# A change to a kernel

A Trainium2 kernel in raw Bass. Each change is traced through the code before it is run; then its result is given, and at the end why.

## The inputs

From the reference program:

~~~python
kernel_name = 'mk_adj_resnorm_d1_adj_r2_959adb'
_drawn_inputs = setup_inputs
def setup_inputs(seed: int=0):
    np.random.seed(seed)
    _w = jnp.asarray
    def _rec_inputs():
        import jax
        import jax.numpy as jnp
        _gk = jax.random.key(seed)
        x = -0.0002928 + 1 * jax.random.normal(jax.random.fold_in(_gk, 1), (8, 1024, 128), jnp.float32)
        _a = jax.random.bernoulli(jax.random.fold_in(_gk, 2), 0.015625, (8, 1024, 1024))
        adj = _a.astype(jnp.int32)
        return (x, adj)
    x, adj = _rec_inputs()
    def _L0_gnn_setup():
        import jax, jax.numpy as jnp
        import numpy as np
        LEAKY_SLOPE = 0.2
        NEG_INF = -9000000000000000.0
        def _edge_scores(h, a_k):
            e = jnp.einsum('bid,bjd->bij', h * a_k[:, 0], h)
            return jax.nn.leaky_relu(e, negative_slope=LEAKY_SLOPE)
        key = jax.random.key(seed)
        k1, k2, k3, k4, k5, k6 = jax.random.split(key, 6)
        B, N, D = (32, 256, 128)
        hidden = jax.random.normal(k1, (B, N, D), dtype=jnp.float32)
        adj = jax.random.randint(k2, (B, N, N), 0, 5, dtype=jnp.int32)
        a_0 = jax.random.normal(k3, (D, 1), dtype=jnp.float32)
        a_1 = jax.random.normal(k4, (D, 1), dtype=jnp.float32)
        a_2 = jax.random.normal(k5, (D, 1), dtype=jnp.float32)
        a_3 = jax.random.normal(k6, (D, 1), dtype=jnp.float32)
        return {'hidden': hidden, 'adj': adj, 'a_0': a_0, 'a_1': a_1, 'a_2': a_2, 'a_3': a_3}
    _L0_gnn_all = _L0_gnn_setup()
    _L0_gnn_in = {k: v for k, v in _L0_gnn_all.items() if k in ('a_0', 'a_1', 'a_2', 'a_3')}
    del _L0_gnn_all
    return {'x': x, 'adj': adj, 'L0_gnn_a_0': _L0_gnn_in['a_0'], 'L0_gnn_a_1': _L0_gnn_in['a_1'], 'L0_gnn_a_2': _L0_gnn_in['a_2'], 'L0_gnn_a_3': _L0_gnn_in['a_3']}
def setup_inputs(seed=0):
    import zlib
    import numpy as np
    out = dict(_drawn_inputs(seed))
    spreads = {}
    factors = {}
    for name, (base, spread) in spreads.items():
        noise = np.random.default_rng([zlib.crc32(name.encode()), seed]).standard_normal(out[name].shape)
        drawn = base * np.exp(spread * noise) if base else spread * noise
        out[name] = jnp.asarray(drawn.astype(out[name].dtype))
    for name, factor in factors.items():
        out[name] = (out[name] * factor).astype(out[name].dtype)
    return out
~~~

## The kernel

This version passes the check below. Parts that the changes do not touch are left out, as marked.

~~~python
import concourse.bass as bass
from concourse import mybir
from contextlib import ExitStack
F32 = mybir.dt.float32
F16 = mybir.dt.float16
BF16 = mybir.dt.bfloat16
I32 = mybir.dt.int32
ALU = mybir.AluOpType
ACT = mybir.ActivationFunctionType
AX_X = mybir.AxisListType.X
P = 128
SLOPE = 0.2
NEG_INF = -9000000000000000.0
EPS = 1e-05
BANK = 512
KINDS = 4
X_SCALE = 2.0 ** 9
AX_SCALE = 2.0 ** 6
X_LIMIT = 64.0
A_LIMIT = 8.0
E_SCALE = X_SCALE * AX_SCALE
NO_EDGE = 2.0 ** 70
MAX_LIMIT = 1e15
VAR_LIMIT = 1e30
WARM_UP = 14
WARM_GAP = 3
P_LOG_SCALE = 6.931471805599453
def gnn_layer(nc, x, adj, a_all, out):
    B, N, D = x.shape
    T = N // P
# ... lines 31 to 34 left out
    with ctx:
        def sb(name, shape, dt=F32):
            return ctx.enter_context(nc.sbuf_tensor(name, shape, dt))
        def ps(name, shape, dt=F32):
            return ctx.enter_context(nc.psum_tensor(name, shape, dt))
        def sem(name):
            return ctx.enter_context(nc.semaphore(name))
        ident = sb("ident", [P, P])
        a_cols = sb("a_cols", [P, KINDS])
        g_x = sb("g_x", [P, T, D])
# ... lines 45 to 86 left out
        G = B * T
        QUADS = G // 4
        x_raw = sb("x_raw", [P, 2, 2, D])
        xs = sb("xs", [P, 32, 2, D])
        x_pair = sb("x_pair", [P, 32, 2, 2, D], F16)
        a_row = sb("a_row", [P, D])
        x_batch = sb("x_batch", [P, T, 2, D], F16)
        warm = sb("warm", [P, BANK], BF16)
        factors = sb("factors", [P, 2, 2, D])
        hT = sb("hT", [P, 4, 16, P], F16)
        adj_in = sb("adj_in", [P, 4, N], I32)
        mask = sb("mask", [P, 4, N], BF16)
# ... lines 99 to 111 left out
        power = sb("power", [P, 2])
        y_out = sb("y_out", [P, 2, 2, D])
        ident_bf = sb("ident_bf", [P, P], BF16)
        ident_f16 = sb("ident_f16", [P, P], F16)
        ones = sb("ones", [P, 1])
        seen_max = sb("seen_max", [P, 4])
        seen_min = sb("seen_min", [P, 4])
        seen_x = sb("seen_x", [P, 1])
        seen_a = sb("seen_a", [P, 1])
        seen_var = sb("seen_var", [P, 2])
        chunk_x = sb("chunk_x", [P, 1])
        faults = sb("faults", [P, 16])
        fault_count = sb("fault_count", [P, 1])
        fault_flag = sb("fault_flag", [1, 1], I32)
        ps_edge = ps("ps_edge", [P, 2, N])
        ps_trans = ps("ps_trans", [P, T, P])
        ps_out = ps("ps_out", [P, BANK])
        ps_prep = ps("ps_prep", [P, 4, 2, P], F16)
        ps_edges = ps_edge[:, 0, :]
        consts_ready = sem("consts_ready")
        a_row_loaded = sem("a_row_loaded")
        x_loaded = [sem(f"x_loaded{k}") for k in range(2)]
        adj_loaded = [sem(f"adj_loaded{k}") for k in range(4)]
        xs_ready = sem("xs_ready")
        high_ready = sem("high_ready")
        x_split = sem("x_split")
        prepT_ready = sem("prepT_ready")
        hT_ready = sem("hT_ready")
        mask_ready = sem("mask_ready")
        edges_ready = sem("edges_ready")
        warm_ready = sem("warm_ready")
        first_loaded = [sem(f"first_loaded{k}") for k in range(2)]
        batch_ready = sem("batch_ready")
# ... lines 145 to 156 left out
        x_checked = sem("x_checked")
        x_joined = sem("x_joined")
# ... lines 159 to 166 left out
        xq = x.rearrange("b (q s p) d -> (b q) p s d", p=P, s=2)
        outq = out.rearrange("b (q s p) d -> (b q) p s d", p=P, s=2)
        adjg = adj.rearrange("b (t p) j -> (b t) p j", p=P)
        def at(ap, k):
            return ap[bass.ds(k, 1)].rearrange("a ... -> (a ...)") if False else ap[bass.ds(k, 1)]
        def general_sync(sp):
            sp.sem_inc(g_stored, 16)
            with sp.Fori(0, B) as b:
                sp.wait_ge(g_o_ready, b * T + 1)
                sp.dma_start(g_x[:, :, :], xd[bass.ds(b, 1)].rearrange("a p t d -> (a p) t d")).then_inc(g_x_loaded, 16)
                with sp.Fori(0, T) as t:
                    sp.wait_ge(g_ahT_ready, b * T + t + 1)
                    sp.dma_start(g_adj[:, :], adjd[bass.ds(b, 1), bass.ds(t, 1)].rearrange("a c p j -> (a c p) j")).then_inc(g_adj_loaded, 16)
                    sp.wait_ge(g_o_ready, b * T + t + 2)
                    sp.dma_start(outd[bass.ds(b, 1), bass.ds(t, 1)].rearrange("a c p d -> (a c p) d"), g_o[:, :]).then_inc(g_stored, 16)
            sp.wait_ge(g_stored, 16 * B * T + 16)
        def general_tensor(pe):
            pe.sem_inc(g_probsT_ready, 1)
# ... lines 185 to 221 left out
        def general_vector(dve):
            for credited in (g_o_ready, g_ahT_ready, g_leaky_ready, g_probsT_copied):
                dve.sem_inc(credited, 1)
            with dve.Fori(0, B) as b:
# ... lines 226 to 229 left out
                with dve.Fori(0, T) as t:
                    g = b * T + t
                    STEPS = 5
# ... lines 233 to 260 left out
                    dve.wait_ge(g_dve_done, g * STEPS + 4)
                    dve.tensor_scalar(g_vareps, g_meanvar[:, 1:2], EPS, None, ALU.add).then_inc(g_var_ready, 1)
                    dve.wait_ge(g_std_ready, g + 1)
                    dve.reciprocal(g_rstd, g_std).then_inc(g_dve_done, 1)
                    dve.wait_ge(g_dve_done, g * STEPS + 5)
                    dve.wait_ge(g_stored, g * 16 + 16)
                    dve.tensor_scalar(g_o[:, :], g_y[:, :], g_meanvar[:, 0:1], g_rstd,
                                      ALU.subtract, ALU.mult).then_inc(g_o_ready, 1)
        START = T // 2
        def load_adj(eng, g, s, first=False):
            if not first:
                eng.wait_ge(mask_ready, g - 3)
            eng.dma_start(adj_in[:, s, :], adjg[bass.ds(g, 1)].rearrange("a p j -> (a p) j")).then_inc(adj_loaded[s], 16)
        def load_x(eng, q, k, first=False):
            if not first:
                eng.wait_ge(xs_ready, q - 1)
                eng.nop(nofuse=True)
                eng.wait_ge(x_checked, q - START - 1)
            eng.dma_start(x_raw[:, k, :, :], xq[bass.ds(q, 1)].rearrange("a p s d -> (a p) s d")).then_inc(x_loaded[k], 16)
        def store_out(eng, q, k):
            eng.wait_ge(out_ready, q + 1)
            eng.dma_start(outq[bass.ds(q, 1)].rearrange("a p s d -> (a p) s d"), y_out[:, k, :, :]).then_inc(out_stored[k], 16)
        def scale_pair(eng, q, i, k, first=False):
            slot = (i % 8) * 4 + 2 * k
            if first:
                eng.wait_ge(first_loaded[i], 16)
            else:
                eng.wait_ge(x_loaded[k], 16 * i - 16)
            raw = g_x[:, 2 * q:2 * q + 2, :] if first else x_raw[:, k, :, :]
            for s in range(2):
                last = eng.tensor_tensor(xs[:, bass.ds(slot + s, 1), :, :].rearrange("p a m d -> p (a m) d"),
                                         raw[:, s:s + 1, :].broadcast_to([P, 2, D]),
                                         factors[:, s, :, :], ALU.mult)
            last.then_inc(xs_ready, 1)
        def high_pair(eng, copy, q, i, k):
            slot = (i % 8) * 4 + 2 * k
            eng.wait_ge(xs_ready, q + 1)
            copy(x_pair[:, bass.ds(slot, 2), 0, :, :], xs[:, bass.ds(slot, 2), :, :]).then_inc(high_ready, 1)
        def rest_pair(eng, q, i, k):
            slot = (i % 8) * 4 + 2 * k
            eng.wait_ge(high_ready, q + 1)
            eng.tensor_tensor(x_pair[:, bass.ds(slot, 2), 1, :, :], xs[:, bass.ds(slot, 2), :, :],
                              x_pair[:, bass.ds(slot, 2), 0, :, :], ALU.subtract).then_inc(x_split, 1)
        def make_mask(pool, g, i, s, first=False):
            pool.wait_ge(adj_loaded[s], 16 * i + 16)
            if not first:
                pool.wait_ge(edges_ready, g - 3)
            pool.nop(nofuse=True)
            pool.tensor_scalar(mask[:, s, :], adj_in[:, s, :], -1.0, NO_EDGE, ALU.add, ALU.mult).then_inc(mask_ready, 1)
        def prepare_transposes(pe, q, i, k, first=False):
            pe.wait_ge(x_split, q + 1)
            if not first:
                pe.wait_ge(hT_ready, q)
            slot = (i % 8) * 4 + 2 * k
            for s in range(2):
                for m in range(2):
                    for kind in range(2):
                        last = pe.transpose(ps_prep[:, 2 * m + kind, s, :],
                                            x_pair[:, bass.ds(slot + s, 1), kind, m, :].rearrange("p a d -> p (a d)"),
                                            ident_f16[:, :])
            last.then_inc(prepT_ready, 1)
        def prepare_copy(eng, copy, q, i, k):
            eng.wait_ge(prepT_ready, q + 1)
            slot = (i % 4) * 4 + 2 * k
            copy(hT[:, :, bass.ds(slot, 2), :], ps_prep[:, :, :, :]).then_inc(hT_ready, 1)
        def edges(pe, g, i, s, b, first=False):
            z = ps_edge[:, s % 2, :]
            tile = (i % 4) * 4 + s
            batch = (b % 2) * T
            pe.wait_ge(hT_ready, b * (T // 2) + T // 2)
            if not first:
                pe.wait_ge(leaky_ready, g - 1)
            for kind, moving in ((2, (0, 1)), (3, (0,))):
                w = hT[:, kind, bass.ds(tile, 1), :].rearrange("p a d -> p (a d)")
                for m in moving:
                    for c in range(N // BANK):
                        pe.matmul(z[:, c * BANK:(c + 1) * BANK], w,
                                  hT[:, m, bass.ds(batch + c * (BANK // P), BANK // P), :].rearrange("p t d -> p (t d)"),
                                  start=(kind == 2 and m == 0), stop=False)
            pe.wait_ge(mask_ready, g + 1)
            for c in range(N // BANK):
                last = pe.matmul(z[:, c * BANK:(c + 1) * BANK], ident_bf[:, :], mask[:, s, c * BANK:(c + 1) * BANK],
                                 start=False, stop=True)
            last.then_inc(edges_ready, 1)
        def slope(act, g, s):
            act.wait_ge(edges_ready, g + 1)
            act.activation(sloped[:, s % 2, :], ps_edge[:, s % 2, :], ACT.Relu, scale=(1.0 - SLOPE) / SLOPE).then_inc(sloped_ready, 1)
        def merge(dve, g, s, first=False):
            dve.wait_ge(sloped_ready, g + 1)
            if not first:
                dve.wait_ge(probs_ready, g - 1)
            dve.nop(nofuse=True)
            dve.tensor_tensor_reduce(out=leaky[:, s % 2, :], in0=ps_edge[:, s % 2, :], in1=sloped[:, s % 2, :],
                                     scale=1.0 / E_SCALE, scalar=-3.0e38, op0=ALU.add, op1=ALU.max,
                                     accum_out=row_max[:, s:s + 1]).then_inc(leaky_ready, 1)
        def bias(dve, g, s):
            dve.wait_ge(leaky_ready, g + 1)
            dve.tensor_scalar(exp_bias[:, s:s + 1], row_max[:, s:s + 1], -1.0, P_LOG_SCALE, ALU.mult, ALU.add).then_inc(bias_ready, 1)
        def exponentials(act, g, s, first=False):
            act.wait_ge(bias_ready, g + 1)
            if not first:
                act.wait_ge(pT_ready, g - 1)
            act.activation(probs[:, s % 2, :], leaky[:, s % 2, :], ACT.Exp, bias=exp_bias[:, s:s + 1],
                           accum_out=prob_sum[:, s:s + 1]).then_inc(probs_ready, 1)
        def transposes(pe, g, s, first=False):
# ... lines 366 to 371 left out
        def split_high(act, g, s, first=False):
            act.wait_ge(pT_ready, g + 1)
            if not first:
                act.wait_ge(pv_ready, g - 1)
            act.activation(pT_hi[:, s % 2, :], ps_trans[:, :, :].rearrange("p t d -> p (t d)"), ACT.Copy).then_inc(hi_ready, 1)
# ... lines 377 to 380 left out
        def gather(pe, g, i, s, first=False):
            if s == 0:
                pe.wait_ge(batch_ready, i + 1)
            pe.wait_ge(lo_ready, g + 1)
            if not first:
                pe.wait_ge(y_ready, g)
            for j in range(T):
# ... lines 388 to 390 left out
                last = pe.matmul(ps_out[:, 0:D], pT_lo[:, s % 2, pj], x_batch[:, j, 0, :], start=False, stop=(j == T - 1))
            last.then_inc(pv_ready, 1)
        def place_batch(dve, i, first=False):
            dve.wait_ge(x_split, (i // 2) * (T // 2) + T // 2)
            if not first:
                dve.wait_ge(pv_ready, 4 * i)
            dve.tensor_copy(x_batch[:, :, :, :], x_pair[:, bass.ds(((i // 2) % 4) * T, T), :, 0, :]).then_inc(batch_ready, 1)
        def invert_sum(dve, g, s):
            dve.wait_ge(probs_ready, g + 1)
            dve.reciprocal(sum_inv[:, s:s + 1], prob_sum[:, s:s + 1]).then_inc(inv_ready, 1)
        def residual(dve, g, i, s, first=False, next_sum=True):
            if not first:
                dve.wait_ge(out_ready, 2 * i - 1 + s // 2)
            dve.wait_ge(pv_ready, g + 1)
            dve.wait_ge(inv_ready, g + 1)
            dve.scalar_tensor_tensor(y_rest[:, s, :], ps_out[:, D:2 * D], sum_inv[:, s:s + 1],
                                     xs[:, bass.ds((i % 8) * 4 + s, 1), 0, :].rearrange("p a d -> p (a d)"),
                                     op0=ALU.mult, op1=ALU.add).then_inc(y_rest_ready, 1)
            if next_sum:
                invert_sum(dve, g + 1, (s + 1) % 4)
            dve.wait_ge(y_rest_ready, g + 1)
            dve.scalar_tensor_tensor(y[:, s, :], ps_out[:, 0:D], sum_inv[:, s:s + 1], y_rest[:, s, :],
                                     op0=ALU.mult, op1=ALU.add).then_inc(y_ready, 1)
        def statistics(dve, g, s):
            dve.wait_ge(y_ready, g + 1)
            dve.bn_stats(stats[:, s, :], y[:, s, :]).then_inc(stats_ready, 1)
        def check_maxima(dve, i):
            dve.wait_ge(leaky_ready, 4 * i + 4)
            dve.tensor_tensor(seen_max[:, :], seen_max[:, :], row_max[:, :], ALU.max).then_inc(dve_chain, 1)
            dve.tensor_tensor(seen_min[:, :], seen_min[:, :], row_max[:, :], ALU.min).then_inc(dve_chain, 1)
            dve.wait_ge(dve_chain, 2 * i + 2)
        def check_x(dve, q, i, k):
            dve.wait_ge(x_joined, q - START + 1)
            dve.wait_ge(x_loaded[k], 16 * i - 16)
            dve.tensor_reduce(chunk_x[:, :], x_raw[:, k, :, :].rearrange("p s d -> p (s d)"), axis=AX_X, op=ALU.max,
                              apply_absolute_value=True).then_inc(x_checked, 1)
            dve.wait_ge(x_checked, q - START + 1)
            dve.tensor_tensor(seen_x[:, :], seen_x[:, :], chunk_x[:, :], ALU.max).then_inc(x_joined, 1)
        def normalise(pool, q, i, k, first=False):
            st = [stats[:, 2 * k:2 * k + 2, c] for c in range(6)]
            v = [ln[:, k, c, :] for c in range(10)]
            n = 6 * q
            pool.wait_ge(stats_ready, 2 * q + 2)
            pool.tensor_tensor(v[0], st[1], st[4], ALU.add)
            pool.tensor_tensor(v[1], st[1], st[4], ALU.subtract)
            pool.tensor_tensor(v[2], st[2], st[5], ALU.add).then_inc(ln_step, 1)
            pool.wait_ge(ln_step, n + 1)
            pool.tensor_tensor(v[3], v[1], v[1], ALU.mult)
            pool.tensor_scalar(v[4], v[2], 4.0 / D, 4.0 * EPS * X_SCALE * X_SCALE, ALU.mult, ALU.add).then_inc(ln_step, 1)
            pool.wait_ge(ln_step, n + 2)
            pool.tensor_tensor(v[5], v[3], v[4], ALU.add).then_inc(ln_step, 1)
            pool.wait_ge(ln_step, n + 3)
            pool.tensor_tensor(v[6], v[5], power[:, :], ALU.pow).then_inc(ln_step, 1)
            pool.tensor_tensor(seen_var[:, :], seen_var[:, :], v[5], ALU.add)
            pool.wait_ge(ln_step, n + 4)
            pool.nop(nofuse=True)
            pool.tensor_scalar(v[7], v[6], 2.0, 1.0, ALU.mult, ALU.mult)
            pool.tensor_tensor(v[8], v[0], v[6], ALU.mult).then_inc(ln_step, 1)
            pool.wait_ge(ln_step, n + 5)
            pool.nop(nofuse=True)
            pool.tensor_scalar(v[9], v[8], -1.0, 1.0, ALU.mult, ALU.mult).then_inc(ln_step, 1)
            pool.wait_ge(ln_step, n + 6)
            if not first:
                pool.wait_ge(out_stored[k], 16 * i)
            pool.nop(nofuse=True)
            for s in range(2):
                last = pool.tensor_scalar(y_out[:, k, s, :], y[:, 2 * k + s, :], v[7][:, s:s + 1], v[9][:, s:s + 1],
                                          ALU.mult, ALU.add)
            last.then_inc(out_ready, 1)
        def needs_general(eng):
            eng.wait_ge(flag_ready, 1)
            return eng.value_load(fault_flag[0:1, 0:1]) != 0
        @block.sync
        def _(sp):
            sp.dma_start(a_row[:, :], a_all[0].rearrange("d a -> a d").broadcast_to([P, D])).then_inc(a_row_loaded, 16)
            for k in range(2):
                h = slice(k * T // 2, (k + 1) * T // 2)
                sp.dma_start(g_x[:, h, :], xd[0, :, h, :]).then_inc(first_loaded[k], 16)
            for g in range(4):
                load_adj(sp, g, g, first=True)
            for q in range(START, 8):
                load_x(sp, q, q % 2, first=(q < START + 2))
            for k in range(KINDS):
                sp.dma_start(a_cols[:, k:k + 1], a_all[k]).then_inc(a_loaded, 16)
            def step(i, with_x, with_out):
                for k in range(2):
                    for s in (2 * k, 2 * k + 1):
                        load_adj(sp, 4 * i + 4 + s, s)
                    if with_out:
                        store_out(sp, 2 * i - 4 + k, k)
                    if with_x:
                        load_x(sp, 2 * i + 8 + k, k)
            step(0, True, False)
            step(1, True, False)
            with sp.Fori(2, QUADS - 4) as i:
                step(i, True, True)
            with sp.Fori(QUADS - 4, QUADS - 1) as i:
                step(i, False, True)
            for i in range(QUADS - 3, QUADS):
                for k in range(2):
                    store_out(sp, 2 * i + k, k)
            for k in range(2):
                sp.wait_ge(out_stored[k], 16 * QUADS)
            with sp.If(needs_general(sp)):
                general_sync(sp)
        @block.gpsimd
        def _(pool):
            pool.memset(ident[:, :], 0.0).then_inc(ident_zeroed, 1)
            pool.memset(power[:, :], -0.5)
            pool.memset(ones[:, :], 1.0)
            pool.memset(factors[:, :, 0, :], X_SCALE)
            pool.memset(seen_var[:, :], 0.0)
            pool.memset(seen_max[:, :], 0.0)
            pool.memset(seen_min[:, :], 0.0)
            pool.wait_ge(ident_zeroed, 1)
            pool.affine_select(out=ident[:, :], in_=ident[:, :], compare_op=ALU.not_equal, fill=1.0, base=0,
                               pattern=[[-1, P]], channel_multiplier=1).then_inc(ident_ready, 1)
            pool.wait_ge(ident_ready, 1)
            pool.tensor_copy(ident_bf[:, :], ident[:, :])
            pool.tensor_copy(ident_f16[:, :], ident[:, :])
            pool.wait_ge(a_row_loaded, 16)
            for s in range(2):
                last = pool.tensor_scalar(factors[:, s, 1, :], a_row[:, :], SLOPE * AX_SCALE, 1.0, ALU.mult, ALU.mult)
            last.then_inc(consts_ready, 1)
            for g in range(4):
                make_mask(pool, g, 0, g, first=True)
            pool.wait_ge(xs_ready, START)
            for q in (START, START + 1):
                scale_pair(pool, q, q // 2, q % 2)
            pool.wait_ge(x_split, START)
            for q in (START, START + 1):
                rest_pair(pool, q, q // 2, q % 2)
            for q in (START + 2, START + 3):
                scale_pair(pool, q, q // 2, q % 2)
            for q in (START + 2, START + 3):
                rest_pair(pool, q, q // 2, q % 2)
            def step(i, with_split, with_norm, first=False):
                for k in range(2):
                    make_mask(pool, 4 * i + 4 + 2 * k, i + 1, 2 * k)
                    if with_split:
                        scale_pair(pool, 2 * i + 8 + k, i + 4, k)
                    make_mask(pool, 4 * i + 5 + 2 * k, i + 1, 2 * k + 1)
                    if with_norm:
                        normalise(pool, 2 * i - 2 + k, i - 1, k, first=first)
                    if with_split:
                        rest_pair(pool, 2 * i + 8 + k, i + 4, k)
            step(0, True, False)
            step(1, True, True, first=True)
            with pool.Fori(2, QUADS - 4) as i:
                step(i, True, True)
            with pool.Fori(QUADS - 4, QUADS - 1) as i:
                step(i, False, True)
            for i in range(QUADS - 2, QUADS):
                for k in range(2):
                    normalise(pool, 2 * i + k, i, k)
        @block.tensor
        def _(pe):
            def keep_warm(count):
                for _ in range(count):
                    pe.matmul(ps_out[:, :], warm[:, 0:P], warm[:, :], start=True, stop=True)
            pe.wait_ge(warm_ready, 1)
            keep_warm(WARM_UP)
            pe.wait_ge(consts_ready, 1)
            for q in range(START):
                prepare_transposes(pe, q, q // 2, q % 2, first=(q == 0))
                keep_warm(WARM_GAP)
            edges(pe, 0, 0, 0, 0, first=True)
            edges(pe, 1, 0, 1, 0, first=True)
            prepare_transposes(pe, START, START // 2, 0)
            edges(pe, 2, 0, 2, 0)
            transposes(pe, 0, 0, first=True)
            prepare_transposes(pe, START + 1, START // 2, 1)
            def step(i, with_prep, first=False):
                for s in range(4):
                    g = 4 * i + s
                    e = s + 3
                    edges(pe, g + 3, i + e // 4, e % 4, i // 2 if s == 0 else (i + 1) // 2)
                    if with_prep and s % 2 == 1:
                        prepare_transposes(pe, 2 * i + 6 + s // 2, i + 3, s // 2)
                    transposes(pe, g + 1, (s + 1) % 4)
                    gather(pe, g, i, s, first=(first and s == 0))
# ... lines 572 to 586 left out
                general_tensor(pe)
        @block.scalar
        def _(act):
            def copy(out_, in_):
                return act.activation(out_, in_, ACT.Copy)
            for q in range(START + 2):
                if q < START:
                    high_pair(act, copy, q, q // 2, q % 2)
                if q >= 2:
                    prepare_copy(act, copy, q - 2, (q - 2) // 2, q % 2)
            high_pair(act, copy, START, START // 2, 0)
            high_pair(act, copy, START + 1, START // 2, 1)
            slope(act, 0, 0)
            slope(act, 1, 1)
            exponentials(act, 0, 0, first=True)
            slope(act, 2, 2)
            high_pair(act, copy, START + 2, START // 2 + 1, 0)
            split_high(act, 0, 0, first=True)
            def step(i, with_split, with_prep, first=False):
                for s in range(4):
                    g = 4 * i + s
                    if with_split and s % 2 == 1:
                        high_pair(act, copy, 2 * i + 8 + s // 2, i + 4, s // 2)
                    exponentials(act, g + 1, (s + 1) % 4, first=(first and s == 0))
                    if first and s == 0:
                        high_pair(act, copy, START + 3, START // 2 + 1, 1)
                    slope(act, g + 3, (s + 3) % 4)
                    split_high(act, g + 1, (s + 1) % 4, first=(first and s == 0))
                    if with_prep and s % 2 == 1:
                        prepare_copy(act, copy, 2 * i + 6 + s // 2, i + 3, s // 2)
            step(0, True, True, first=True)
            with act.Fori(1, QUADS - 4) as i:
                step(i, True, True)
            with act.Fori(QUADS - 4, QUADS - 3) as i:
                step(i, False, True)
            with act.Fori(QUADS - 3, QUADS - 1) as i:
                step(i, False, False)
            g = G - 4
            for s in range(3):
                exponentials(act, g + s + 1, s + 1)
                if s == 0:
                    slope(act, G - 1, 3)
                split_high(act, g + s + 1, s + 1)
            with act.If(needs_general(act)):
                general_scalar(act)
        @block.vector
        def _(dve):
            dve.memset(warm[:, :], 0.0).then_inc(warm_ready, 1)
            dve.wait_ge(consts_ready, 1)
            for q in range(START + 1):
                if q < START:
                    scale_pair(dve, q, q // 2, q % 2, first=True)
                if q >= 1:
                    rest_pair(dve, q - 1, (q - 1) // 2, (q - 1) % 2)
            dve.tensor_reduce(seen_a[:, :], a_row[:, :], axis=AX_X, op=ALU.max, apply_absolute_value=True)
            dve.tensor_reduce(seen_x[:, :], g_x[:, :, :].rearrange("p t d -> p (t d)"), axis=AX_X, op=ALU.max,
                              apply_absolute_value=True).then_inc(x_joined, 1)
            check_x(dve, START, START // 2, 0)
            check_x(dve, START + 1, START // 2, 1)
            merge(dve, 0, 0, first=True)
            bias(dve, 0, 0)
            prepare_copy(dve, dve.tensor_copy, START, START // 2, 0)
            merge(dve, 1, 1, first=True)
            bias(dve, 1, 1)
            prepare_copy(dve, dve.tensor_copy, START + 1, START // 2, 1)
            check_x(dve, START + 2, START // 2 + 1, 0)
            check_x(dve, START + 3, START // 2 + 1, 1)
            def step(i, with_prep, with_check, first=False, second=False, last=False):
                for s in range(4):
                    g = 4 * i + s
                    before = (g - 1, i - 1 if s == 0 else i, (s + 3) % 4)
                    nothing_before = first and s == 0
                    split_rest(dve, g, s)
                    if nothing_before:
                        invert_sum(dve, g, s)
                    else:
                        residual(dve, *before, first=(first or (second and s == 0)))
                    if s == 0:
                        place_batch(dve, i, first=first)
                    if s == 2:
                        check_maxima(dve, i)
                    if not (last and s >= 2):
                        merge(dve, g + 2, (s + 2) % 4)
                    if not nothing_before:
                        statistics(dve, g - 1, before[2])
                    if not (last and s >= 2):
                        bias(dve, g + 2, (s + 2) % 4)
                    if with_check and s % 2 == 1:
                        check_x(dve, 2 * i + 8 + s // 2, i + 4, s // 2)
            step(0, True, True, first=True)
            step(1, True, True, second=True)
            with dve.Fori(2, QUADS - 4) as i:
                step(i, True, True)
            with dve.Fori(QUADS - 4, QUADS - 3) as i:
                step(i, True, False)
            with dve.Fori(QUADS - 3, QUADS - 1) as i:
                step(i, False, False)
            step(QUADS - 1, False, False, last=True)
            residual(dve, G - 1, QUADS - 1, 3, next_sum=False)
            statistics(dve, G - 1, 3)
            dve.wait_ge(out_ready, 2 * QUADS)
            dve.wait_ge(dve_chain, 2 * QUADS)
            dve.tensor_scalar(faults[:, 0:4], seen_max[:, :], MAX_LIMIT, None, ALU.is_ge)
            dve.tensor_scalar(faults[:, 4:8], seen_min[:, :], -MAX_LIMIT, None, ALU.is_le)
            dve.tensor_scalar(faults[:, 8:10], seen_var[:, :], VAR_LIMIT, None, ALU.is_lt).then_inc(dve_chain, 1)
            dve.tensor_scalar(faults[:, 10:11], seen_x[:, :], X_LIMIT, None, ALU.is_ge)
            dve.tensor_scalar(faults[:, 11:12], seen_a[:, :], A_LIMIT, None, ALU.is_ge)
            dve.wait_ge(dve_chain, 2 * QUADS + 1)
            dve.tensor_scalar(faults[:, 8:10], faults[:, 8:10], -1.0, 1.0, ALU.mult, ALU.add).then_inc(dve_chain, 1)
            dve.wait_ge(dve_chain, 2 * QUADS + 2)
            dve.tensor_reduce(fault_count[:, :], faults[:, 0:12], axis=AX_X, op=ALU.add).then_inc(faults_ready, 1)
            dve.wait_ge(faults_summed, 1)
            dve.tensor_copy(fault_flag[:, :], ps_out[0:1, 0:1]).then_inc(flag_ready, 1)
# ... lines 700 to 702 left out
def kernel(x, adj, L0_gnn_a_0, L0_gnn_a_1, L0_gnn_a_2, L0_gnn_a_3):
# ... lines 704 to 709 left out
    for name, a in given.items():
        a = np.ascontiguousarray(a)
        arrays[f"in_{name}"] = a
        aps[name] = nc.dram_tensor(f"in_{name}", a.shape, mybir.dt.from_np(a.dtype), kind="ExternalInput").ap()
    out = nc.dram_tensor("out", arrays["in_x"].shape, mybir.dt.from_np(arrays["in_x"].dtype), kind="ExternalOutput").ap()
# ... lines 715 to 718 left out
~~~

## The check

Each version is built for the chip and then run in the instruction-level simulator with its race detector on. The run must end, and the outputs must be finite and agree with the reference within bounds. A version can fail by a data race, a semaphore race, a deadlock, NaN or inf, wrong values, a read of memory that it has not written, or a refusal by the build. The simulator fills memory that was never written with NaN and refuses most reads of bytes that still belong to an earlier tile.

## Change 1, to the kernel above

~~~diff
--- before.py
+++ after.py
@@ -8,6 +8,7 @@
 ALU = mybir.AluOpType
 ACT = mybir.ActivationFunctionType
 AX_X = mybir.AxisListType.X
+AX_XY = mybir.AxisListType.XY
 P = 128
 SLOPE = 0.2
 NEG_INF = -9000000000000000.0
@@ -87,12 +88,13 @@
         G = B * T
         QUADS = G // 4
         x_raw = sb("x_raw", [P, 2, 2, D])
-        xs = sb("xs", [P, 32, 2, D])
-        x_pair = sb("x_pair", [P, 32, 2, 2, D], F16)
-        a_row = sb("a_row", [P, D])
+        xs = sb("xs", [P, 32, D])
+        x_pair = sb("x_pair", [P, 32, 2, D], F16)
+        x_factor = sb("x_factor", [P, 2, D])
+        a_0 = sb("a_0", [P, 1])
+        a_factor = sb("a_factor", [P, 1])
         x_batch = sb("x_batch", [P, T, 2, D], F16)
         warm = sb("warm", [P, BANK], BF16)
-        factors = sb("factors", [P, 2, 2, D])
         hT = sb("hT", [P, 4, 16, P], F16)
         adj_in = sb("adj_in", [P, 4, N], I32)
         mask = sb("mask", [P, 4, N], BF16)
@@ -112,7 +114,6 @@
         power = sb("power", [P, 2])
         y_out = sb("y_out", [P, 2, 2, D])
         ident_bf = sb("ident_bf", [P, P], BF16)
-        ident_f16 = sb("ident_f16", [P, P], F16)
         ones = sb("ones", [P, 1])
         seen_max = sb("seen_max", [P, 4])
         seen_min = sb("seen_min", [P, 4])
@@ -126,16 +127,19 @@
         ps_edge = ps("ps_edge", [P, 2, N])
         ps_trans = ps("ps_trans", [P, T, P])
         ps_out = ps("ps_out", [P, BANK])
-        ps_prep = ps("ps_prep", [P, 4, 2, P], F16)
+        ps_prep = ps("ps_prep", [P, 2, P])
         ps_edges = ps_edge[:, 0, :]
         consts_ready = sem("consts_ready")
-        a_row_loaded = sem("a_row_loaded")
+        a_0_loaded = sem("a_0_loaded")
+        x_factor_ready = sem("x_factor_ready")
+        factor_ready = sem("factor_ready")
         x_loaded = [sem(f"x_loaded{k}") for k in range(2)]
         adj_loaded = [sem(f"adj_loaded{k}") for k in range(4)]
         xs_ready = sem("xs_ready")
         high_ready = sem("high_ready")
         x_split = sem("x_split")
         prepT_ready = sem("prepT_ready")
+        prep_high_ready = sem("prep_high_ready")
         hT_ready = sem("hT_ready")
         mask_ready = sem("mask_ready")
         edges_ready = sem("edges_ready")
@@ -167,8 +171,6 @@
         xq = x.rearrange("b (q s p) d -> (b q) p s d", p=P, s=2)
         outq = out.rearrange("b (q s p) d -> (b q) p s d", p=P, s=2)
         adjg = adj.rearrange("b (t p) j -> (b t) p j", p=P)
-        def at(ap, k):
-            return ap[bass.ds(k, 1)].rearrange("a ... -> (a ...)") if False else ap[bass.ds(k, 1)]
         def general_sync(sp):
             sp.sem_inc(g_stored, 16)
             with sp.Fori(0, B) as b:
@@ -274,8 +276,7 @@
         def load_x(eng, q, k, first=False):
             if not first:
                 eng.wait_ge(xs_ready, q - 1)
-                eng.nop(nofuse=True)
-                eng.wait_ge(x_checked, q - START - 1)
+                eng.wait_ge(prepT_ready, q - 1)
             eng.dma_start(x_raw[:, k, :, :], xq[bass.ds(q, 1)].rearrange("a p s d -> (a p) s d")).then_inc(x_loaded[k], 16)
         def store_out(eng, q, k):
             eng.wait_ge(out_ready, q + 1)
@@ -287,42 +288,48 @@
             else:
                 eng.wait_ge(x_loaded[k], 16 * i - 16)
             raw = g_x[:, 2 * q:2 * q + 2, :] if first else x_raw[:, k, :, :]
-            for s in range(2):
-                last = eng.tensor_tensor(xs[:, bass.ds(slot + s, 1), :, :].rearrange("p a m d -> p (a m) d"),
-                                         raw[:, s:s + 1, :].broadcast_to([P, 2, D]),
-                                         factors[:, s, :, :], ALU.mult)
-            last.then_inc(xs_ready, 1)
-        def high_pair(eng, copy, q, i, k):
+            eng.tensor_tensor(xs[:, bass.ds(slot, 2), :], raw, x_factor[:, :, :], ALU.mult).then_inc(xs_ready, 1)
+        def high_pair(act, q, i, k):
             slot = (i % 8) * 4 + 2 * k
-            eng.wait_ge(xs_ready, q + 1)
-            copy(x_pair[:, bass.ds(slot, 2), 0, :, :], xs[:, bass.ds(slot, 2), :, :]).then_inc(high_ready, 1)
+            act.wait_ge(xs_ready, q + 1)
+            act.activation(x_pair[:, bass.ds(slot, 2), 0, :], xs[:, bass.ds(slot, 2), :], ACT.Copy).then_inc(high_ready, 1)
         def rest_pair(eng, q, i, k):
             slot = (i % 8) * 4 + 2 * k
             eng.wait_ge(high_ready, q + 1)
-            eng.tensor_tensor(x_pair[:, bass.ds(slot, 2), 1, :, :], xs[:, bass.ds(slot, 2), :, :],
-                              x_pair[:, bass.ds(slot, 2), 0, :, :], ALU.subtract).then_inc(x_split, 1)
+            eng.tensor_tensor(x_pair[:, bass.ds(slot, 2), 1, :], xs[:, bass.ds(slot, 2), :],
+                              x_pair[:, bass.ds(slot, 2), 0, :], ALU.subtract).then_inc(x_split, 1)
         def make_mask(pool, g, i, s, first=False):
             pool.wait_ge(adj_loaded[s], 16 * i + 16)
             if not first:
                 pool.wait_ge(edges_ready, g - 3)
             pool.nop(nofuse=True)
             pool.tensor_scalar(mask[:, s, :], adj_in[:, s, :], -1.0, NO_EDGE, ALU.add, ALU.mult).then_inc(mask_ready, 1)
+        def prep_place(k, first):
+            return ps_trans[:, 0:2, :] if first and k == 1 else ps_prep[:, :, :]
         def prepare_transposes(pe, q, i, k, first=False):
-            pe.wait_ge(x_split, q + 1)
+            if first:
+                pe.wait_ge(first_loaded[i], 16)
+            else:
+                pe.wait_ge(x_loaded[k], 16 * i - 16)
             if not first:
                 pe.wait_ge(hT_ready, q)
-            slot = (i % 8) * 4 + 2 * k
+            elif q >= 2:
+                pe.wait_ge(hT_ready, q - 1)
             for s in range(2):
-                for m in range(2):
-                    for kind in range(2):
-                        last = pe.transpose(ps_prep[:, 2 * m + kind, s, :],
-                                            x_pair[:, bass.ds(slot + s, 1), kind, m, :].rearrange("p a d -> p (a d)"),
-                                            ident_f16[:, :])
+                last = pe.transpose(prep_place(k, first)[:, s, :], g_x[:, 2 * q + s, :] if first else x_raw[:, k, s, :], ident[:, :])
             last.then_inc(prepT_ready, 1)
-        def prepare_copy(eng, copy, q, i, k):
-            eng.wait_ge(prepT_ready, q + 1)
-            slot = (i % 4) * 4 + 2 * k
-            copy(hT[:, :, bass.ds(slot, 2), :], ps_prep[:, :, :, :]).then_inc(hT_ready, 1)
+        def prepare_high(act, q, i, k, first=False):
+            act.wait_ge(prepT_ready, q + 1)
+            tiles = bass.ds((i % 4) * 4 + 2 * k, 2)
+            act.activation(hT[:, 0, tiles, :], prep_place(k, first), ACT.Copy, scale=X_SCALE)
+            act.activation(hT[:, 2, tiles, :], prep_place(k, first), ACT.Copy, scale=a_factor[:, 0:1]).then_inc(prep_high_ready, 1)
+        def prepare_rest(dve, q, i, k, first=False):
+            dve.wait_ge(prep_high_ready, q + 1)
+            tiles = bass.ds((i % 4) * 4 + 2 * k, 2)
+            dve.scalar_tensor_tensor(hT[:, 1, tiles, :], prep_place(k, first), X_SCALE, hT[:, 0, tiles, :],
+                                     op0=ALU.mult, op1=ALU.subtract)
+            dve.scalar_tensor_tensor(hT[:, 3, tiles, :], prep_place(k, first), a_factor[:, 0:1], hT[:, 2, tiles, :],
+                                     op0=ALU.mult, op1=ALU.subtract).then_inc(hT_ready, 1)
         def edges(pe, g, i, s, b, first=False):
             z = ps_edge[:, s % 2, :]
             tile = (i % 4) * 4 + s
@@ -394,7 +401,7 @@
             dve.wait_ge(x_split, (i // 2) * (T // 2) + T // 2)
             if not first:
                 dve.wait_ge(pv_ready, 4 * i)
-            dve.tensor_copy(x_batch[:, :, :, :], x_pair[:, bass.ds(((i // 2) % 4) * T, T), :, 0, :]).then_inc(batch_ready, 1)
+            dve.tensor_copy(x_batch[:, :, :, :], x_pair[:, bass.ds(((i // 2) % 4) * T, T), :, :]).then_inc(batch_ready, 1)
         def invert_sum(dve, g, s):
             dve.wait_ge(probs_ready, g + 1)
             dve.reciprocal(sum_inv[:, s:s + 1], prob_sum[:, s:s + 1]).then_inc(inv_ready, 1)
@@ -404,7 +411,7 @@
             dve.wait_ge(pv_ready, g + 1)
             dve.wait_ge(inv_ready, g + 1)
             dve.scalar_tensor_tensor(y_rest[:, s, :], ps_out[:, D:2 * D], sum_inv[:, s:s + 1],
-                                     xs[:, bass.ds((i % 8) * 4 + s, 1), 0, :].rearrange("p a d -> p (a d)"),
+                                     xs[:, bass.ds((i % 8) * 4 + s, 1), :].rearrange("p a d -> p (a d)"),
                                      op0=ALU.mult, op1=ALU.add).then_inc(y_rest_ready, 1)
             if next_sum:
                 invert_sum(dve, g + 1, (s + 1) % 4)
@@ -419,12 +426,12 @@
             dve.tensor_tensor(seen_max[:, :], seen_max[:, :], row_max[:, :], ALU.max).then_inc(dve_chain, 1)
             dve.tensor_tensor(seen_min[:, :], seen_min[:, :], row_max[:, :], ALU.min).then_inc(dve_chain, 1)
             dve.wait_ge(dve_chain, 2 * i + 2)
-        def check_x(dve, q, i, k):
-            dve.wait_ge(x_joined, q - START + 1)
-            dve.wait_ge(x_loaded[k], 16 * i - 16)
-            dve.tensor_reduce(chunk_x[:, :], x_raw[:, k, :, :].rearrange("p s d -> p (s d)"), axis=AX_X, op=ALU.max,
+        def check_x(dve, i):
+            dve.wait_ge(batch_ready, i + 1)
+            dve.tensor_reduce(chunk_x[:, :], x_batch[:, bass.ds((i % 2) * 4, 4), 0, :], axis=AX_XY, op=ALU.max,
                               apply_absolute_value=True).then_inc(x_checked, 1)
-            dve.wait_ge(x_checked, q - START + 1)
+        def join_x(dve, i):
+            dve.wait_ge(x_checked, i + 1)
             dve.tensor_tensor(seen_x[:, :], seen_x[:, :], chunk_x[:, :], ALU.max).then_inc(x_joined, 1)
         def normalise(pool, q, i, k, first=False):
             st = [stats[:, 2 * k:2 * k + 2, c] for c in range(6)]
@@ -462,7 +469,7 @@
             return eng.value_load(fault_flag[0:1, 0:1]) != 0
         @block.sync
         def _(sp):
-            sp.dma_start(a_row[:, :], a_all[0].rearrange("d a -> a d").broadcast_to([P, D])).then_inc(a_row_loaded, 16)
+            sp.dma_start(a_0[:, :], a_all[0]).then_inc(a_0_loaded, 16)
             for k in range(2):
                 h = slice(k * T // 2, (k + 1) * T // 2)
                 sp.dma_start(g_x[:, h, :], xd[0, :, h, :]).then_inc(first_loaded[k], 16)
@@ -498,7 +505,8 @@
             pool.memset(ident[:, :], 0.0).then_inc(ident_zeroed, 1)
             pool.memset(power[:, :], -0.5)
             pool.memset(ones[:, :], 1.0)
-            pool.memset(factors[:, :, 0, :], X_SCALE)
+            pool.memset(seen_x[:, :], 0.0)
+            pool.memset(x_factor[:, :, :], X_SCALE).then_inc(x_factor_ready, 1)
             pool.memset(seen_var[:, :], 0.0)
             pool.memset(seen_max[:, :], 0.0)
             pool.memset(seen_min[:, :], 0.0)
@@ -506,12 +514,7 @@
             pool.affine_select(out=ident[:, :], in_=ident[:, :], compare_op=ALU.not_equal, fill=1.0, base=0,
                                pattern=[[-1, P]], channel_multiplier=1).then_inc(ident_ready, 1)
             pool.wait_ge(ident_ready, 1)
-            pool.tensor_copy(ident_bf[:, :], ident[:, :])
-            pool.tensor_copy(ident_f16[:, :], ident[:, :])
-            pool.wait_ge(a_row_loaded, 16)
-            for s in range(2):
-                last = pool.tensor_scalar(factors[:, s, 1, :], a_row[:, :], SLOPE * AX_SCALE, 1.0, ALU.mult, ALU.mult)
-            last.then_inc(consts_ready, 1)
+            pool.tensor_copy(ident_bf[:, :], ident[:, :]).then_inc(consts_ready, 1)
             for g in range(4):
                 make_mask(pool, g, 0, g, first=True)
             pool.wait_ge(xs_ready, START)
@@ -520,25 +523,21 @@
             pool.wait_ge(x_split, START)
             for q in (START, START + 1):
                 rest_pair(pool, q, q // 2, q % 2)
-            for q in (START + 2, START + 3):
-                scale_pair(pool, q, q // 2, q % 2)
-            for q in (START + 2, START + 3):
-                rest_pair(pool, q, q // 2, q % 2)
             def step(i, with_split, with_norm, first=False):
                 for k in range(2):
                     make_mask(pool, 4 * i + 4 + 2 * k, i + 1, 2 * k)
                     if with_split:
-                        scale_pair(pool, 2 * i + 8 + k, i + 4, k)
+                        scale_pair(pool, 2 * i + 6 + k, i + 3, k)
                     make_mask(pool, 4 * i + 5 + 2 * k, i + 1, 2 * k + 1)
                     if with_norm:
                         normalise(pool, 2 * i - 2 + k, i - 1, k, first=first)
                     if with_split:
-                        rest_pair(pool, 2 * i + 8 + k, i + 4, k)
+                        rest_pair(pool, 2 * i + 6 + k, i + 3, k)
             step(0, True, False)
             step(1, True, True, first=True)
-            with pool.Fori(2, QUADS - 4) as i:
+            with pool.Fori(2, QUADS - 3) as i:
                 step(i, True, True)
-            with pool.Fori(QUADS - 4, QUADS - 1) as i:
+            with pool.Fori(QUADS - 3, QUADS - 1) as i:
                 step(i, False, True)
             for i in range(QUADS - 2, QUADS):
                 for k in range(2):
@@ -552,14 +551,14 @@
             keep_warm(WARM_UP)
             pe.wait_ge(consts_ready, 1)
             for q in range(START):
-                prepare_transposes(pe, q, q // 2, q % 2, first=(q == 0))
+                prepare_transposes(pe, q, q // 2, q % 2, first=True)
                 keep_warm(WARM_GAP)
             edges(pe, 0, 0, 0, 0, first=True)
             edges(pe, 1, 0, 1, 0, first=True)
             prepare_transposes(pe, START, START // 2, 0)
             edges(pe, 2, 0, 2, 0)
+            prepare_transposes(pe, START + 1, START // 2, 1)
             transposes(pe, 0, 0, first=True)
-            prepare_transposes(pe, START + 1, START // 2, 1)
             def step(i, with_prep, first=False):
                 for s in range(4):
                     g = 4 * i + s
@@ -587,40 +586,35 @@
                 general_tensor(pe)
         @block.scalar
         def _(act):
-            def copy(out_, in_):
-                return act.activation(out_, in_, ACT.Copy)
-            for q in range(START + 2):
-                if q < START:
-                    high_pair(act, copy, q, q // 2, q % 2)
-                if q >= 2:
-                    prepare_copy(act, copy, q - 2, (q - 2) // 2, q % 2)
-            high_pair(act, copy, START, START // 2, 0)
-            high_pair(act, copy, START + 1, START // 2, 1)
+            act.wait_ge(factor_ready, 1)
+            for q in range(START):
+                prepare_high(act, q, q // 2, q % 2, first=True)
+            for q in range(START):
+                high_pair(act, q, q // 2, q % 2)
             slope(act, 0, 0)
+            high_pair(act, START, START // 2, 0)
             slope(act, 1, 1)
             exponentials(act, 0, 0, first=True)
+            prepare_high(act, START, START // 2, 0)
+            high_pair(act, START + 1, START // 2, 1)
             slope(act, 2, 2)
-            high_pair(act, copy, START + 2, START // 2 + 1, 0)
+            prepare_high(act, START + 1, START // 2, 1)
             split_high(act, 0, 0, first=True)
-            def step(i, with_split, with_prep, first=False):
+            def step(i, with_prep, first=False):
                 for s in range(4):
                     g = 4 * i + s
-                    if with_split and s % 2 == 1:
-                        high_pair(act, copy, 2 * i + 8 + s // 2, i + 4, s // 2)
+                    if with_prep and s % 2 == 1:
+                        high_pair(act, 2 * i + 6 + s // 2, i + 3, s // 2)
                     exponentials(act, g + 1, (s + 1) % 4, first=(first and s == 0))
-                    if first and s == 0:
-                        high_pair(act, copy, START + 3, START // 2 + 1, 1)
                     slope(act, g + 3, (s + 3) % 4)
                     split_high(act, g + 1, (s + 1) % 4, first=(first and s == 0))
                     if with_prep and s % 2 == 1:
-                        prepare_copy(act, copy, 2 * i + 6 + s // 2, i + 3, s // 2)
-            step(0, True, True, first=True)
-            with act.Fori(1, QUADS - 4) as i:
-                step(i, True, True)
-            with act.Fori(QUADS - 4, QUADS - 3) as i:
-                step(i, False, True)
+                        prepare_high(act, 2 * i + 6 + s // 2, i + 3, s // 2)
+            step(0, True, first=True)
+            with act.Fori(1, QUADS - 3) as i:
+                step(i, True)
             with act.Fori(QUADS - 3, QUADS - 1) as i:
-                step(i, False, False)
+                step(i, False)
             g = G - 4
             for s in range(3):
                 exponentials(act, g + s + 1, s + 1)
@@ -632,26 +626,26 @@
         @block.vector
         def _(dve):
             dve.memset(warm[:, :], 0.0).then_inc(warm_ready, 1)
-            dve.wait_ge(consts_ready, 1)
-            for q in range(START + 1):
-                if q < START:
-                    scale_pair(dve, q, q // 2, q % 2, first=True)
-                if q >= 1:
-                    rest_pair(dve, q - 1, (q - 1) // 2, (q - 1) % 2)
-            dve.tensor_reduce(seen_a[:, :], a_row[:, :], axis=AX_X, op=ALU.max, apply_absolute_value=True)
-            dve.tensor_reduce(seen_x[:, :], g_x[:, :, :].rearrange("p t d -> p (t d)"), axis=AX_X, op=ALU.max,
-                              apply_absolute_value=True).then_inc(x_joined, 1)
-            check_x(dve, START, START // 2, 0)
-            check_x(dve, START + 1, START // 2, 1)
+            dve.wait_ge(x_factor_ready, 1)
+            for q in (0, 1):
+                scale_pair(dve, q, q // 2, q % 2, first=True)
+            dve.wait_ge(a_0_loaded, 16)
+            dve.tensor_scalar(a_factor[:, :], a_0[:, :], SLOPE * AX_SCALE, 1.0, ALU.mult, ALU.mult).then_inc(factor_ready, 1)
+            dve.wait_ge(factor_ready, 1)
+            for q in (2, 3):
+                scale_pair(dve, q, q // 2, q % 2, first=True)
+            for q in range(START):
+                prepare_rest(dve, q, q // 2, q % 2, first=True)
+            dve.tensor_reduce(seen_a[:, :], a_0[:, :], axis=AX_X, op=ALU.max, apply_absolute_value=True)
+            for q in range(START):
+                rest_pair(dve, q, q // 2, q % 2)
             merge(dve, 0, 0, first=True)
             bias(dve, 0, 0)
-            prepare_copy(dve, dve.tensor_copy, START, START // 2, 0)
             merge(dve, 1, 1, first=True)
             bias(dve, 1, 1)
-            prepare_copy(dve, dve.tensor_copy, START + 1, START // 2, 1)
-            check_x(dve, START + 2, START // 2 + 1, 0)
-            check_x(dve, START + 3, START // 2 + 1, 1)
-            def step(i, with_prep, with_check, first=False, second=False, last=False):
+            prepare_rest(dve, START, START // 2, 0)
+            prepare_rest(dve, START + 1, START // 2, 1)
+            def step(i, even_prep, odd_prep, first=False, second=False, last=False):
                 for s in range(4):
                     g = 4 * i + s
                     before = (g - 1, i - 1 if s == 0 else i, (s + 3) % 4)
@@ -671,15 +665,21 @@
                         statistics(dve, g - 1, before[2])
                     if not (last and s >= 2):
                         bias(dve, g + 2, (s + 2) % 4)
-                    if with_check and s % 2 == 1:
-                        check_x(dve, 2 * i + 8 + s // 2, i + 4, s // 2)
-            step(0, True, True, first=True)
+                    if s == 0 and even_prep:
+                        prepare_rest(dve, 2 * i + 5, i + 2, 1)
+                    if s == 1:
+                        check_x(dve, i)
+                    if s == 2 and odd_prep:
+                        prepare_rest(dve, 2 * i + 6, i + 3, 0)
+                    if s == 3:
+                        join_x(dve, i)
+            step(0, False, True, first=True)
             step(1, True, True, second=True)
-            with dve.Fori(2, QUADS - 4) as i:
+            with dve.Fori(2, QUADS - 3) as i:
                 step(i, True, True)
-            with dve.Fori(QUADS - 4, QUADS - 3) as i:
+            with dve.Fori(QUADS - 3, QUADS - 2) as i:
                 step(i, True, False)
-            with dve.Fori(QUADS - 3, QUADS - 1) as i:
+            with dve.Fori(QUADS - 2, QUADS - 1) as i:
                 step(i, False, False)
             step(QUADS - 1, False, False, last=True)
             residual(dve, G - 1, QUADS - 1, 3, next_sum=False)
@@ -689,7 +689,7 @@
             dve.tensor_scalar(faults[:, 0:4], seen_max[:, :], MAX_LIMIT, None, ALU.is_ge)
             dve.tensor_scalar(faults[:, 4:8], seen_min[:, :], -MAX_LIMIT, None, ALU.is_le)
             dve.tensor_scalar(faults[:, 8:10], seen_var[:, :], VAR_LIMIT, None, ALU.is_lt).then_inc(dve_chain, 1)
-            dve.tensor_scalar(faults[:, 10:11], seen_x[:, :], X_LIMIT, None, ALU.is_ge)
+            dve.tensor_scalar(faults[:, 10:11], seen_x[:, :], X_LIMIT * X_SCALE, None, ALU.is_ge)
             dve.tensor_scalar(faults[:, 11:12], seen_a[:, :], A_LIMIT, None, ALU.is_ge)
             dve.wait_ge(dve_chain, 2 * QUADS + 1)
             dve.tensor_scalar(faults[:, 8:10], faults[:, 8:10], -1.0, 1.0, ALU.mult, ALU.add).then_inc(dve_chain, 1)
~~~

### Trace

1. The diff, hunk by hunk, with B=8, T=8, START=4, G=64, QUADS=16.
- `AX_XY` is a new name.
- `xs` becomes [P,32,D] and `x_pair` becomes [P,32,2,D]. `a_row`, `factors` and `ident_f16` go. `x_factor`, `a_0` and `a_factor` arrive.
- `ps_prep` becomes fp32 [P,2,P]. `a_row_loaded` goes, and four semaphores arrive (`a_0_loaded`, `x_factor_ready`, `factor_ready`, `prep_high_ready`).
- `load_x` waits on `prepT_ready` instead of `x_checked`.
- The transposes read raw x. `prepare_high` (ACT) and `prepare_rest` (DVE) fill `hT`.
- `place_batch`, `residual` and `check_x`/`join_x` are reindexed.
- Pool's split runs one quad later, and the ACT and DVE schedules and loop bounds change.
- The fault threshold for `seen_x` is multiplied by `X_SCALE`.

2. Space. `ps_edge` takes 8192 B, `ps_trans` 4096 and `ps_out` 2048. `ps_prep` holds 1024 B of data and starts at byte 14336, bank 7. The data total is 15360 of 16384 B. SBUF shrinks, since `xs` alone loses 16 KiB.

3. Does every new name have a writer before its reader?
- `x_factor` is memset with `.then_inc(x_factor_ready, 1)`, and DVE waits for it. Pool reads it on its own queue after `pool.wait_ge(xs_ready, START)`, which DVE raises only after waiting for `x_factor_ready`.
- `a_0` is loaded, then `dve.wait_ge(a_0_loaded, 16)`. `a_factor` raises `factor_ready`, which both DVE and ACT wait for.
- `seen_x` is memset just before `x_factor` on Pool, so the same increment covers it.
- DVE lost its `consts_ready` wait. `seen_max` and `seen_min` are first read in `check_maxima(0)`, after `merge`, which waits for `sloped_ready`, hence `edges_ready`, hence PE, which waited for `consts_ready`. The memsets precede that increment on Pool. The chain holds.
- `ident` is complete before `consts_ready`, because Pool waits for `ident_ready`.

4. Is `hT` the same data? Old index `2*m+kind` gave 0/1 for x high/rest and 2/3 for a·x high/rest. New: 0 is fp16(x·512), 1 its rest, 2 fp16(x·a_factor), 3 its rest. After the transpose the partition is d, so a [P,1] scale is the right axis, and `a_factor` is a_0·SLOPE·AX_SCALE as before. `edges` still reads weights 2 and 3 against moving 0 and 1. An x near 6 gives about 3000 in fp16, within range.

5. Are the operands legal? The transposes are fp32 in, fp32 PSUM out, with the fp32 `ident`. In `prepare_rest` only `prep_place` is in PSUM and `hT` is SBUF, so one PSUM tensor input. The output is fp16 in SBUF. ACT accepts a [128,1] pointer scale. The reduction over `AX_XY` takes [P,4,128] to [P,1].

6. First transposes and PSUM reuse. q=0 goes to `ps_prep`, q=1 to `ps_trans[:, 0:2, :]`. q=2 waits `hT_ready`≥1 and q=3 waits ≥2. `hT_ready` comes from DVE, which waited for `prep_high_ready`, so both readers of the place have finished. Can ACT and DVE collide on a bank? ACT on q=1 reads bank 4 while DVE on q=0 reads bank 7. ACT on q=2 needs `prepT_ready`≥3, hence `hT_ready`≥1. The later calls wait `hT_ready`≥q before reusing bank 7. `transposes(0)` is partly left out, but `edges(0)` already waited `hT_ready`≥4, after the last read of bank 4.

7. Startup order, is there a cycle? PE: edges 0 and 1, transposes q=4, edges 2, transposes q=5 (`hT_ready`≥5). DVE: merge 0, bias 0, merge 1, bias 1, rest 4. ACT: slope 0, high 4, slope 1, exp 0, prepare_high 4. exp 0 needs only bias 0, and high 4 needs Pool's scale of 4, which follows masks 0..3. Rest 4 therefore arrives and PE goes on. ACT's slope 2 needs edges 2, issued before q=5's transposes, so prepare_high 5 and rest 5 follow. Pool's rest 5 needs high 5, which ACT issues before slope 2. SP's load of q=6 needs `prepT_ready`≥5 and `xs_ready`≥5, and q=7 needs 6 and 6. Both are supplied.

8. Step 0. Pool does mask 4, scale 6, mask 5, rest 6, mask 6, scale 7, mask 7, rest 7. SP loads adj 4 and 5, then x 8 (`prepT_ready`≥7), then adj 6. Does PE need mask 6 before it transposes q=6? No: it does that at s=1 after edges 4, while mask 6 is for s=3. Transposing 6 needs `hT_ready`≥6, raised before DVE's step 0. Transposing 7 at s=3 needs rest 6, which DVE does at s=2, and prepare_high 6 is ACT's s=1. Edges 6 needs merge 4, also DVE's s=2, earlier.

9. Middle step i. PE at s=1 needs `hT_ready`≥2i+6, so rest 2i+5, done at DVE s=0. That needs prepare_high 2i+5, ACT step i-1 s=3. PE at s=3 needs rest 2i+6, DVE s=2. High 2i+6 needs Pool's scale at k=0 behind mask 4i+4, whose `edges_ready`≥4i+1 came from step i-1. SP's x 2i+8 waits for transposes of 2i+6, PE s=1, needing only adj 4i+4. Edges of batch b at step 2b-1, s=1 need `hT_ready`≥4b+4, so q=4b+3=2i+5, again DVE s=0.

10. Last trips. DVE odd_prep for i=0..12 gives 6, 8, …, 30, and even_prep for 1..13 gives 7, …, 31. They interleave in order. ACT's prepare_high ends at i=12, q=31. Pool's split ends at i=12, q=31, where `x_loaded`≥16·14=224 equals the 14 loads per slot. SP loads end at i=11, q=31. The final PE range is in left-out lines. `place_batch(14)` needs `x_split`≥32, and 4 from DVE plus 28 from Pool meet it.

11. Overwrites. `x_raw` is now read by Pool's scale and PE only, and `load_x` waits for both. `hT` tiles of q=8 are rewritten after `prepT_ready`≥9. PE issues those transposes after edges 8, and its matmuls complete in program order, so batch 0's reads (g≤7) are over. `xs` at scale 2i+6 replaces quad i-5, and Pool has by then passed normalisation waits that cover it. Pool is one quad less far ahead than before.

12. `check_x`/`join_x`. `check_x(i)` waits `batch_ready`≥i+1 and reads half (i%2) of `x_batch`, so two trips cover a batch. `join_x` waits `x_checked`≥i+1. The next write of `chunk_x` lost its `x_joined` wait. Between `join_x(i)` and `check_x(i+1)` lie a merge and a bias that waits for that merge's `leaky_ready`. DVE is strict FIFO, so the earlier join is finished, and the `seen_x` chain closes the same way. The last join is followed by a residual that waits for its own `y_rest_ready`. The threshold 64·512 matches the scaled data.

13. Do left-out lines use `ident_f16`, `at` or `factors`? The printed lines do not show it. In `load_x` the `nop` between waits is gone, but `residual` also stacks waits before a dynamic operand.

14. Weighing. No fault was found. The riskiest new accesses are the two-engine reads of `prep_place` and their reuse by PE, closed by `dve.wait_ge(prep_high_ready, q + 1)` and `pe.wait_ge(hT_ready, q)` (`q - 1` in the first round). The forecast is a pass, with some doubt left for the same-engine `chunk_x` rewrite and the unseen lines.

Verdict before the run: it passes the check (chance of passing: 82 in 100).

### Result

The version passed the check.

## Why change 1 passed

A near version failed with a data race:

~~~text
PsumBankConflict: PSUM bank conflict (core 0): Activation READ(ps_prep) and the earlier PE WRITE(ps_prep) both use PSUM bank 7, partitions 0-31, and nothing orders them: the earlier instruction is PE instruction #21 and engine Activation is only synchronized with PE instructions through #16.
Prior Instruction I-910 :  PE Matmult out=[dt.float32@ps_prep_set+384:[[512, 128], [1, 128]]] in=[dt.float32@ident_set:[[128, 128], [1, 128]], dt.float32@g_x_set+384:[[1024, 128], [1, 128]]] start_tensor_calc=True stop_tensor_calc=True is_transpose=True tile_size=(128, 128) tile_position=(0, 0)  update:S[prepT_ready]++1
[cut]
~~~

From that version to this one (the hunks that bear on the fault; 4 others are left out):

~~~diff
--- before.py
+++ after.py
@@ -127,8 +128,9 @@
         ps_trans = ps("ps_trans", [P, T, P])
         ps_out = ps("ps_out", [P, BANK])
-        ps_prep = ps("ps_prep", [P, 2, 2, P])
+        ps_prep = ps("ps_prep", [P, 2, P])
         ps_edges = ps_edge[:, 0, :]
         consts_ready = sem("consts_ready")
         a_0_loaded = sem("a_0_loaded")
+        x_factor_ready = sem("x_factor_ready")
         factor_ready = sem("factor_ready")
         x_loaded = [sem(f"x_loaded{k}") for k in range(2)]
@@ -304,4 +305,6 @@
             pool.nop(nofuse=True)
             pool.tensor_scalar(mask[:, s, :], adj_in[:, s, :], -1.0, NO_EDGE, ALU.add, ALU.mult).then_inc(mask_ready, 1)
+        def prep_place(k, first):
+            return ps_trans[:, 0:2, :] if first and k == 1 else ps_prep[:, :, :]
         def prepare_transposes(pe, q, i, k, first=False):
             if first:
@@ -309,20 +312,22 @@
             else:
                 pe.wait_ge(x_loaded[k], 16 * i - 16)
-            if not first or q >= 2:
+            if not first:
+                pe.wait_ge(hT_ready, q)
+            elif q >= 2:
                 pe.wait_ge(hT_ready, q - 1)
             for s in range(2):
-                last = pe.transpose(ps_prep[:, k, s, :], g_x[:, 2 * q + s, :] if first else x_raw[:, k, s, :], ident[:, :])
+                last = pe.transpose(prep_place(k, first)[:, s, :], g_x[:, 2 * q + s, :] if first else x_raw[:, k, s, :], ident[:, :])
             last.then_inc(prepT_ready, 1)
-        def prepare_high(act, q, i, k):
+        def prepare_high(act, q, i, k, first=False):
             act.wait_ge(prepT_ready, q + 1)
             tiles = bass.ds((i % 4) * 4 + 2 * k, 2)
-            act.activation(hT[:, 0, tiles, :], ps_prep[:, k, :, :], ACT.Copy, scale=X_SCALE)
-            act.activation(hT[:, 2, tiles, :], ps_prep[:, k, :, :], ACT.Copy, scale=a_factor[:, 0:1]).then_inc(prep_high_ready, 1)
-        def prepare_rest(dve, q, i, k):
+            act.activation(hT[:, 0, tiles, :], prep_place(k, first), ACT.Copy, scale=X_SCALE)
+            act.activation(hT[:, 2, tiles, :], prep_place(k, first), ACT.Copy, scale=a_factor[:, 0:1]).then_inc(prep_high_ready, 1)
+        def prepare_rest(dve, q, i, k, first=False):
             dve.wait_ge(prep_high_ready, q + 1)
             tiles = bass.ds((i % 4) * 4 + 2 * k, 2)
-            dve.scalar_tensor_tensor(hT[:, 1, tiles, :], ps_prep[:, k, :, :], X_SCALE, hT[:, 0, tiles, :],
+            dve.scalar_tensor_tensor(hT[:, 1, tiles, :], prep_place(k, first), X_SCALE, hT[:, 0, tiles, :],
                                      op0=ALU.mult, op1=ALU.subtract)
-            dve.scalar_tensor_tensor(hT[:, 3, tiles, :], ps_prep[:, k, :, :], a_factor[:, 0:1], hT[:, 2, tiles, :],
+            dve.scalar_tensor_tensor(hT[:, 3, tiles, :], prep_place(k, first), a_factor[:, 0:1], hT[:, 2, tiles, :],
                                      op0=ALU.mult, op1=ALU.subtract).then_inc(hT_ready, 1)
         def edges(pe, g, i, s, b, first=False):
@@ -583,5 +589,5 @@
             act.wait_ge(factor_ready, 1)
             for q in range(START):
-                prepare_high(act, q, q // 2, q % 2)
+                prepare_high(act, q, q // 2, q % 2, first=True)
             for q in range(START):
                 high_pair(act, q, q // 2, q % 2)
@@ -629,5 +636,5 @@
                 scale_pair(dve, q, q // 2, q % 2, first=True)
             for q in range(START):
-                prepare_rest(dve, q, q // 2, q % 2)
+                prepare_rest(dve, q, q // 2, q % 2, first=True)
             dve.tensor_reduce(seen_a[:, :], a_0[:, :], axis=AX_X, op=ALU.max, apply_absolute_value=True)
             for q in range(START):
~~~

The place most easily broken is the PSUM home of the prepared transposes. In the first round PE can transpose q+1 while ACT, then DVE, still read q. In the near version `ps_prep` was `[P, 2, 2, P]` fp32, 2048 B per partition. Both k halves therefore shared bank 7, and the wait `hT_ready` ≥ `q - 1`, which first-round pairs 0 and 1 skip altogether, let PE run one pair ahead.

The message shows that case. PE #21 writes `ps_prep` at element 384 from `g_x` at 384, which is k=1, s=1, tile 3, so q=1. Activation is synchronized only through #16, which is q=0's last transpose (14 warm-up matmuls plus 2). Different columns of one bank do not help. The Trainium skill says two engines on the same bank and quadrant collide whatever the address, and that the chip neither arbitrates nor stalls.

In this version `prep_place` sends odd first-round pairs to `ps_trans[:, 0:2, :]` (bank 4) and even ones to `ps_prep` (bank 7). `pe.wait_ge(hT_ready, q - 1)` then guards reuse two pairs later. All later pairs use bank 7 alone, behind `pe.wait_ge(hT_ready, q)`. DVE raises `hT_ready` after waiting for `prep_high_ready`, so both readers have finished with the bank.

The trace in hindsight. The forecast was right. Step 6 decided it: q=0 in bank 7, q=1 in bank 4, reuse behind `hT_ready`≥1 and ≥2, then ≥q. It never asks outright whether PE's write of q=1 meets ACT's read of q=0, but the banks it lists answer that. Recounted: PSUM 8192+4096+2048+1024=15360 B of data, `x_loaded` 16·15−16=224 against 14 loads per slot, rest pairs 6 to 30 and 7 to 31. Step 13 rests on left-out lines and, for the dropped `nop`, on the likeness to `residual`. The pass settles both for the build and simulator. It also settles the `chunk_x` doubt of step 12 there. Nothing was run on a chip.

To carry over. When a PSUM buffer is double-buffered so that PE writes one half while ACT or DVE reads the other, compute each half's bank from its byte offset. Halves within one 2 KiB bank and quadrant need the full reader wait, and separate banks allow running one ahead.
